# A change to a kernel

A Trainium2 kernel in raw Bass. Each change is traced through the code before it is run; then its result is given, and at the end why.

## The inputs

From the reference program:

~~~python
kernel_name = 'mk_conv_seq_d2_conv_nchw512_0d2925'
_drawn_inputs = setup_inputs
def setup_inputs(seed: int = 0):
    np.random.seed(seed)
    _w = jnp.asarray
    def _rec_inputs():
        import jax
        import jax.numpy as jnp
        _gk = jax.random.key(seed)
        x = 7.22e-05 + 1 * jax.random.normal(jax.random.fold_in(_gk, 1), (4, 512, 64, 64), jnp.float32)
        return x
    x = _rec_inputs()
    def _L0_conv_setup():
        import jax, jax.numpy as jnp
        import numpy as np
        B, C, H, W = (4, 512, 64, 64)
        CI = C // 4
        key = jax.random.key(seed)
        ks = jax.random.split(key, 9)
        s = 1.0 / np.sqrt(C)
        si = 1.0 / np.sqrt(CI)
        return {'x': jax.random.normal(ks[0], (B, C, H, W), dtype=jnp.float32), 'wq': jax.random.uniform(ks[1], (CI, C), jnp.float32, -s, s), 'bq': jax.random.uniform(ks[2], (CI,), jnp.float32, -s, s), 'wk': jax.random.uniform(ks[3], (CI, C), jnp.float32, -s, s), 'bk': jax.random.uniform(ks[4], (CI,), jnp.float32, -s, s), 'wv': jax.random.uniform(ks[5], (CI, C), jnp.float32, -s, s), 'bv': jax.random.uniform(ks[6], (CI,), jnp.float32, -s, s), 'wo': jax.random.uniform(ks[7], (C, CI), jnp.float32, -si, si), 'bo': jax.random.uniform(ks[8], (C,), jnp.float32, -si, si)}
    _L0_conv_all = _L0_conv_setup()
    _L0_conv_in = {k: v for k, v in _L0_conv_all.items() if k in ('wq', 'bq', 'wk', 'bk', 'wv', 'bv', 'wo', 'bo', )}
    del _L0_conv_all
    def _L1_conv_setup():
        import jax, jax.numpy as jnp
        import numpy as np
        CB = 4
        CD = 128
        key = jax.random.key(seed)
        kx, kw = jax.random.split(key)
        x = jax.random.normal(kx, (8, 512, 128, 128), dtype=jnp.float32)
        wc = jax.random.normal(kw, (CB, CD, CD), dtype=jnp.float32) * 0.02
        return {'x': x, 'wc': wc}
    _L1_conv_all = _L1_conv_setup()
    _L1_conv_in = {k: v for k, v in _L1_conv_all.items() if k in ('wc', )}
    del _L1_conv_all
    return {
        "x": x,
        "L0_conv_wq": _L0_conv_in["wq"],
        "L0_conv_bq": _L0_conv_in["bq"],
        "L0_conv_wk": _L0_conv_in["wk"],
        "L0_conv_bk": _L0_conv_in["bk"],
        "L0_conv_wv": _L0_conv_in["wv"],
        "L0_conv_bv": _L0_conv_in["bv"],
        "L0_conv_wo": _L0_conv_in["wo"],
        "L0_conv_bo": _L0_conv_in["bo"],
        "L1_conv_wc": _L1_conv_in["wc"],
    }
def setup_inputs(seed=0):
    import zlib
    import numpy as np
    out = dict(_drawn_inputs(seed))
    spreads = {}
    factors = {'L0_conv_bq': 4.046, 'L0_conv_bk': 8.0, 'L0_conv_bv': 3.607}
    for name, (base, spread) in spreads.items():
        noise = np.random.default_rng([zlib.crc32(name.encode()), seed]).standard_normal(out[name].shape)
        drawn = base * np.exp(spread * noise) if base else spread * noise
        out[name] = jnp.asarray(drawn.astype(out[name].dtype))
    for name, factor in factors.items():
        out[name] = (out[name] * factor).astype(out[name].dtype)
    return out
~~~

## The kernel

This version passes the check below. Parts that the changes do not touch are left out, as marked.

~~~python
import concourse.bass as bass
from concourse import mybir
from contextlib import ExitStack
def attention_conv_kernel(nc: bass.Bass, x: bass.AP, wq: bass.AP, bq: bass.AP, wk: bass.AP,
                          bk: bass.AP, wv: bass.AP, bv: bass.AP, wo: bass.AP, bo: bass.AP,
                          wc: bass.AP, out: bass.AP):
    fp32 = mybir.dt.float32
    fp32r = mybir.dt.float32r
    ALU = mybir.AluOpType
    ACT = mybir.ActivationFunctionType
    AX = mybir.AxisListType
    B, C, H, W = x.shape
    N = H * W
    P = 128
    CT = C // P
    QC = 512
    CHUNKS = N // QC
    PAIRS = N // P // 2
    PT = QC // P
    RING = 4
    SPLIT_AT = PAIRS // 2 - 2
    assert wq.shape[0] == P and wc.shape[1] == P and PAIRS == 2 * CHUNKS and PAIRS >= 8
# ... lines 23 to 25 left out
    with ctx:
        def sb(name, shape, dt=fp32):
            return ctx.enter_context(nc.sbuf_tensor(name, shape, dt))
        def sem(name):
            return ctx.enter_context(nc.semaphore(name))
        wT_hi = sb("wT_hi", [P, 3, CT, P], fp32r)
        wT_lo = sb("wT_lo", [P, 3, CT, P], fp32r)
        M_sb = sb("M_sb", [P, CT, P])
        woM = sb("woM", [P, CT, P])
# ... lines 35 to 37 left out
        bo_c = sb("bo_c", [P, CT])
        y_bias = sb("y_bias", [P, CT])
        ident = sb("ident", [P, P])
        ones = sb("ones", [P, P])
        s_sb = sb("s_sb", [P, PAIRS, 2, QC])
        w_nat = s_sb[:, 0:2, :, :].rearrange("p a b n -> p (a b) n")
        wo_nat = s_sb[:, 2, 0, :].rearrange("p (g c) -> p g c", g=CT)
        x_raw = sb("x_raw", [P, CT, QC])
        xs_hi = sb("xs_hi", [P, CT, QC], fp32r)
        xs_lo = sb("xs_lo", [P, CT, QC], fp32r)
        k_hi = sb("k_hi", [P, N], fp32r)
        k_lo = sb("k_lo", [P, N], fp32r)
        v_nat = sb("v_nat", [P, PAIRS, P])
        v_hi = sb("v_hi", [P, PAIRS, P], fp32r)
        v_lo = sb("v_lo", [P, PAIRS, P], fp32r)
        q_hi = sb("q_hi", [P, QC], fp32r)
        q_lo = sb("q_lo", [P, QC], fp32r)
        p_nat = sb("p_nat", [P, RING, QC])
        p_hi = sb("p_hi", [P, RING, QC], fp32r)
        p_lo = sb("p_lo", [P, RING, QC], fp32r)
        max_sb = sb("max_sb", [P, QC])
        max_col = sb("max_col", [P, PT])
        max_all = sb("max_all", [P, QC])
        sum_sb = sb("sum_sb", [P, QC])
        sum2_sb = sb("sum2_sb", [P, QC])
        rsum_col = sb("rsum_col", [P, PT])
        rsum_all = sb("rsum_all", [P, QC])
        diag = sb("diag", [P, PT, P])
        a_sb = sb("a_sb", [P, QC])
        def bank(name, shape):
            return ctx.enter_context(nc.psum_tensor(name, shape, fp32))
        s_ps = bank("s_ps", [P, 2, 2, QC])
        pv_ps = bank("pv_ps", [P, QC])
        p_ps = bank("p_ps", [P, QC])
# ... lines 72 to 78 stand in the diff
        consts_ready = sem("consts_ready")
        ident_zero = sem("ident_zero")
        m_ready = sem("m_ready")
        setup_ps = sem("setup_ps")
        setup_hi = sem("setup_hi")
        setup_saved = sem("setup_saved")
        xkv_loaded = [sem(f"xkv_loaded{t}") for t in range(CHUNKS)]
        xq_loaded = sem("xq_loaded")
        xy_loaded = sem("xy_loaded")
        y_stored = sem("y_stored")
        xkv_hi = sem("xkv_hi")
        xkv_lo = sem("xkv_lo")
        xkv_used = sem("xkv_used")
        k_ready = sem("k_ready")
        k_hi_done = sem("k_hi_done")
        k_lo_done = sem("k_lo_done")
        v_hi_done = sem("v_hi_done")
        v_lo_done = sem("v_lo_done")
        v_nat_done = sem("v_nat_done")
        xq_hi = sem("xq_hi")
        xq_lo = sem("xq_lo")
        q_ready = sem("q_ready")
        q_hi_done = sem("q_hi_done")
        q_lo_done = sem("q_lo_done")
        s_ready = sem("s_ready")
        s_saved = sem("s_saved")
        max_done = sem("max_done")
        maxt_ready = sem("maxt_ready")
        maxcol_done = sem("maxcol_done")
        maxdiag_done = sem("maxdiag_done")
        maxb_ready = sem("maxb_ready")
        maxb_saved = sem("maxb_saved")
        sub_done = sem("sub_done")
        expn_done = sem("expn_done")
        exps_done = sem("exps_done")
        p_lo_done = sem("p_lo_done")
# ... lines 115 to 120 stand in the diff
        rsumb_ready = sem("rsumb_ready")
        rsum_saved = sem("rsum_saved")
        a_done = sem("a_done")
        y_ready = sem("y_ready")
        y_saved = sem("y_saved")
# ... lines 126 to 132 stand in the diff
            sp.sem_inc(y_stored, START)
            for n, w in enumerate((wq, wk, wv)):
                sp.dma_start(w_nat[:, n, :], w).then_inc(w_loaded, 16)
            sp.dma_start(wo_nat, wo.rearrange("(g p) c -> p g c", p=P)).then_inc(w_loaded, 16)
            sp.dma_start(M_sb[:, :, :], wc.rearrange("g j k -> j g k")).then_inc(w_loaded, 16)
            for column, bias in ((bq_c, bq), (bk_c, bk), (bv_c, bv)):
                sp.dma_start(column[:, :], bias.rearrange("(p a) -> p a", a=1)).then_inc(w_loaded, 16)
            for g in range(CT):
                sp.dma_start(bo_c[:, g:g + 1], bo[g * P:(g + 1) * P].rearrange("(p a) -> p a", a=1))\
                  .then_inc(w_loaded, 16)
            def x_chunk(b, t):
                return x_v[:, bass.ds(b, 1), :, bass.ds(t * QC, QC)].rearrange("p a c n -> p (a c) n")
            def load_kv(b, n):
                sp.dma_start(s_sb[:, 2 * n:2 * n + 2, :, :].rearrange("p a b n -> p (a b) n"),
                             x_chunk(b, n)).then_inc(xkv_loaded[n], 16)
            def load_q(b, t):
                sp.dma_start(x_raw[:, :, :], x_chunk(b, t)).then_inc(xq_loaded, 16)
            def load_y(b, t):
                sp.dma_start(x_raw[:, :, :], x_chunk(b, t)).then_inc(xy_loaded, 16)
            def store(b, t, g):
# ... lines 153 to 184 stand in the diff
            sp.wait_ge(y_stored, START + 16 * B * CHUNKS)
        @block.tensor
        def _(pe):
            pe.sem_inc(q_ready, START)
            pe.wait_ge(w_loaded, 16 * LOADS)
            pe.wait_ge(consts_ready, 2)
            for n in range(3):
                if n:
                    pe.wait_ge(setup_saved, n)
                for c in range(CT):
                    mm = pe.transpose(max_ps[:, c * P:(c + 1) * P], w_nat[:, n, c * P:(c + 1) * P],
                                      ident[:, :])
                mm.then_inc(setup_ps, 1)
            pe.wait_ge(m_ready, 1)
            for g in range(CT):
                pe.wait_ge(setup_saved, 3 + g)
                pe.matmul(max_ps[:, 0:P], wo_nat[:, g, :], M_sb[:, g, :], start=True, stop=True)\
                  .then_inc(setup_ps, 1)
            pe.wait_ge(setup_saved, 3 + CT)
            for g in range(CT):
                pe.matmul(max_ps[:, g:g + 1], woM[:, g, :], bv_c[:, :], start=True, stop=False)
                mm = pe.matmul(max_ps[:, g:g + 1], M_sb[:, g, :], bo_c[:, g:g + 1],
                               start=False, stop=True)
            mm.then_inc(setup_ps, 1)
            pe.wait_ge(setup_saved, SETUP_STEPS)
            def split_product(o, a_lo, a_hi, b_lo, b_hi, start, stop, **more):
                pe.matmul(o, a_lo, b_hi, start=start, stop=False, **more)
                pe.matmul(o, a_hi, b_lo, start=False, stop=False, **more)
                return pe.matmul(o, a_hi, b_hi, start=False, stop=stop, **more)
            def keys_values(t, n):
                u = t % 2
                if t >= 2:
                    pe.wait_ge(k_lo_done, n - 1)
                    pe.wait_ge(v_lo_done, n - 1)
                    pe.wait_ge(v_nat_done, n - 1)
                for c in range(CT):
                    pe.wait_ge(xkv_lo, CT * n + c + 1)
                    x_lo, x_hi = xs_lo[:, c, :], xs_hi[:, c, :]
                    mm = split_product(s_ps[:, u, 0, :], wT_lo[:, 1, c, :], wT_hi[:, 1, c, :], x_lo, x_hi,
                                       start=(c == 0), stop=(c == CT - 1))
                    if c == CT - 1:
                        mm.then_inc(k_ready, 1)
                    for k in range(PT):
                        block_k = slice(k * P, (k + 1) * P)
                        mm = split_product(s_ps[:, u, 1, block_k], x_lo[:, block_k], x_hi[:, block_k],
                                           wT_lo[:, 2, c, :], wT_hi[:, 2, c, :],
                                           start=(c == 0 and k == 0), stop=(c == CT - 1),
                                           skip_group_check=True)
                    mm.then_inc(xkv_used, 1)
            def queries(g):
                for c in range(CT):
                    pe.wait_ge(xq_lo, CT * g + c + 1)
                    mm = split_product(q_ps, wT_lo[:, 0, c, :], wT_hi[:, 0, c, :], xs_lo[:, c, :],
                                       xs_hi[:, c, :], start=(c == 0), stop=(c == CT - 1))
                mm.then_inc(q_ready, 1)
            def scores(p, g):
                if p >= 2:
                    pe.wait_ge(s_saved, PAIRS * g + p - 1)
                for h in range(2):
                    keys = slice((2 * p + h) * P, (2 * p + h + 1) * P)
                    mm = split_product(s_ps[:, p % 2, h, :], k_lo[:, keys], k_hi[:, keys],
                                       q_lo[:, :], q_hi[:, :], start=True, stop=True)
                mm.then_inc(s_ready, 1)
            def values(p, g):
                r = p % RING
                pe.wait_ge(expn_done, PAIRS * g + p + 1)
                pe.matmul(pv_ps[:, :], v_nat[:, p, :], p_nat[:, r, :], start=(p == 0), stop=False)
                pe.wait_ge(p_lo_done, PAIRS * g + p + 1)
                split_product(pv_ps[:, :], v_lo[:, p, :], v_hi[:, p, :], p_lo[:, r, :], p_hi[:, r, :],
                              start=False, stop=(p == LAST)).then_inc(pv_done, 1)
            def max_transpose(g):
                pe.wait_ge(max_done, 2 * PAIRS * (g + 1))
                for k in range(PT):
                    mm = pe.transpose(max_t[:, k, :], max_sb[:, k * P:(k + 1) * P], ident[:, :])
                mm.then_inc(maxt_ready, 1)
            def max_broadcast(g):
                pe.wait_ge(maxdiag_done, g + 1)
# ... lines 262 to 342 stand in the diff
        @block.scalar
        def _(act):
            act.sem_inc(y_saved, START)
            def split_x_kv(t, image, n):
                act.wait_ge(xkv_loaded[t], 16 * (image + 1))
                for c in range(CT):
                    if t:
                        act.wait_ge(xkv_used, CT * (n - 1) + c + 1)
                    act.activation(xs_hi[:, c, :], s_sb[:, 2 * t + c // 2, c % 2, :], ACT.Copy)\
                       .then_inc(xkv_hi, 1)
            def keys_values(t, n):
                u = t % 2
                act.wait_ge(k_ready, n + 1)
                act.activation(k_hi[:, t * QC:(t + 1) * QC], s_ps[:, u, 0, :], ACT.Identity,
                               bias=bk_c[:, :]).then_inc(k_hi_done, 1)
                v_blocks = s_ps[:, u, 1, :].rearrange("p (a h c) -> p a h c", h=2, c=P)
                act.wait_ge(xkv_used, CT * (n + 1))
                act.activation(v_hi[:, 2 * t:2 * t + 2, :], v_blocks[:, :, 1, :], ACT.Copy)\
                   .then_inc(v_hi_done, 1)
                act.activation(v_nat[:, 2 * t:2 * t + 2, :], v_blocks[:, :, 0, :], ACT.Copy)\
                   .then_inc(v_nat_done, 1)
            def split_x(c, g):
                act.wait_ge(xq_loaded, 16 * (g + 1))
                act.activation(xs_hi[:, c, :], x_raw[:, c, :], ACT.Copy).then_inc(xq_hi, 1)
            def queries(g):
                act.wait_ge(q_ready, START + g + 1)
                act.activation(q_hi[:, :], q_ps, ACT.Identity, bias=bq_c[:, :]).then_inc(q_hi_done, 1)
            def scores(p, g, over=None):
                act.wait_ge(s_ready, PAIRS * g + p + 1)
                if over is not None:
                    act.wait_ge(exps_done, PAIRS * over + p + 1)
                act.activation(s_sb[:, p, :, :], s_ps[:, p % 2, :, :], ACT.Copy).then_inc(s_saved, 1)
            def exp_whole(p, g):
                act.wait_ge(sub_done, PAIRS * g + p + 1)
                if p >= RING:
                    act.wait_ge(pv_done, PAIRS * g + p - RING + 1)
                    act.wait_ge(sum_done, PAIRS * g + p - RING + 1)
                act.activation(p_nat[:, p % RING, :], s_sb[:, p, 0, :], ACT.Exp).then_inc(expn_done, 1)
            def exp_split(p, g):
                act.activation(p_hi[:, p % RING, :], s_sb[:, p, 1, :], ACT.Exp)
                if p:
                    act.wait_ge(sum2_done, PAIRS * g + p)
                act.activation(p_ps[:, :], s_sb[:, p, 1, :], ACT.Exp).then_inc(exps_done, 1)
# ... lines 386 to 392 stand in the diff
                        scores(p - 1, g + 1, over=g)
                    exp_split(p, g)
                    if project and SPLIT_AT <= p < SPLIT_AT + CT:
                        split_x(p - SPLIT_AT, g + 2)
                    if renew is not None and p % 2 == 1:
                        t = p // 2
                        if t:
                            keys_values(t - 1, g + 1 + t - 1)
                        split_x_kv(t, renew, g + 1 + t)
                if ahead:
                    scores(LAST, g + 1, over=g)
                if project:
# ... lines 405 to 420 stand in the diff
                for p in range(PAIRS):
                    scores(p, g0)
# ... lines 423 to 439 stand in the diff
        @block.gpsimd
        def _(pool):
            pool.memset(ones[:, :], 1.0).then_inc(consts_ready, 1)
            pool.memset(ident[:, :], 0.0).then_inc(ident_zero, 1)
            pool.wait_ge(ident_zero, 1)
            pool.affine_select(out=ident[:, :], in_=ident[:, :], compare_op=ALU.not_equal, fill=1.0,
                               base=0, pattern=[[-1, P]], channel_multiplier=1).then_inc(consts_ready, 1)
            def split_x(c, g):
                pool.wait_ge(xq_hi, CT * g + c + 1)
                pool.tensor_tensor(xs_lo[:, c, :], x_raw[:, c, :], xs_hi[:, c, :].bitcast(fp32),
                                   ALU.subtract).then_inc(xq_lo, 1)
            def chunk(g, project):
                pool.wait_ge(maxb_saved, g + 1)
                for p in range(PAIRS):
                    pool.tensor_tensor(s_sb[:, p, :, :], s_sb[:, p, :, :],
                                       max_all[:, None, :].broadcast_to([P, 2, QC]), ALU.subtract)\
                        .then_inc(sub_done, 1)
                if project:
                    for c in range(CT):
                        split_x(c, g + 2)
            with pool.Fori(0, B) as b:
                g0 = b * CHUNKS
                for g in (g0, g0 + 1):
                    for c in range(CT):
                        split_x(c, g)
                with pool.Fori(0, CHUNKS - 2) as t:
                    chunk(g0 + t, True)
                chunk(g0 + CHUNKS - 2, False)
                chunk(g0 + CHUNKS - 1, False)
        @block.vector
        def _(dve):
            dve.sem_inc(a_done, START)
            dve.wait_ge(consts_ready, 2)
            dve.wait_ge(w_loaded, 16 * LOADS)
            for g in range(CT):
                add = dve.tensor_tensor(M_sb[:, g, :], M_sb[:, g, :], ident[:, :], ALU.add)
            add.then_inc(m_ready, 1)
            for n in range(3):
                dve.wait_ge(setup_ps, n + 1)
                hi = wT_hi[:, n, :, :].rearrange("p c o -> p (c o)")
                dve.tensor_copy(hi, max_ps[:, :]).then_inc(setup_hi, 1)
                dve.wait_ge(setup_hi, n + 1)
                dve.tensor_tensor(wT_lo[:, n, :, :].rearrange("p c o -> p (c o)"), max_ps[:, :],
                                  hi.bitcast(fp32), ALU.subtract).then_inc(setup_saved, 1)
            for g in range(CT):
                dve.wait_ge(setup_ps, 4 + g)
                dve.tensor_copy(woM[:, g, :], max_ps[:, 0:P]).then_inc(setup_saved, 1)
            dve.wait_ge(setup_ps, 4 + CT)
            dve.tensor_copy(y_bias[:, :], max_ps[:, 0:CT]).then_inc(setup_saved, 1)
            def split_x_kv(t, n):
                for c in range(CT):
                    dve.wait_ge(xkv_hi, CT * n + c + 1)
                    dve.tensor_tensor(xs_lo[:, c, :], s_sb[:, 2 * t + c // 2, c % 2, :],
                                      xs_hi[:, c, :].bitcast(fp32), ALU.subtract).then_inc(xkv_lo, 1)
            def keys_values(t, n):
                u = t % 2
                dve.wait_ge(k_hi_done, n + 1)
                cols = slice(t * QC, (t + 1) * QC)
                dve.scalar_tensor_tensor(out=k_lo[:, cols], in0=s_ps[:, u, 0, :], scalar=bk_c[:, :],
                                         in1=k_hi[:, cols].bitcast(fp32), op0=ALU.add,
                                         op1=ALU.subtract).then_inc(k_lo_done, 1)
                dve.wait_ge(v_hi_done, n + 1)
                dve.wait_ge(v_nat_done, n + 1)
                v_blocks = s_ps[:, u, 1, :].rearrange("p (a h c) -> p a h c", h=2, c=P)
                dve.tensor_tensor(v_lo[:, 2 * t:2 * t + 2, :], v_blocks[:, :, 1, :],
                                  v_hi[:, 2 * t:2 * t + 2, :].bitcast(fp32), ALU.subtract)\
                   .then_inc(v_lo_done, 1)
            def queries(g):
                dve.wait_ge(q_hi_done, g + 1)
# ... lines 509 to 515 stand in the diff
                if p == 0 and h == 0:
                    dve.tensor_copy(max_ps[:, :], tile).then_inc(max_done, 1)
                    return
                dve.wait_ge(max_done, 2 * (PAIRS * g + p) + h)
                to = max_sb if (p == LAST and h == 1) else max_ps
                dve.tensor_tensor(to[:, :], tile, max_ps[:, :], ALU.max).then_inc(max_done, 1)
            def sum_whole(p, g):
                dve.wait_ge(expn_done, PAIRS * g + p + 1)
                tile = p_nat[:, p % RING, :]
                if p == 0:
# ... lines 526 to 533 stand in the diff
                    dve.wait_ge(pv_done, PAIRS * g + p - RING + 1)
                dve.tensor_tensor(p_lo[:, p % RING, :], p_ps[:, :], p_hi[:, p % RING, :].bitcast(fp32),
                                  ALU.subtract).then_inc(p_lo_done, 1)
            def sum_split(p, g):
                if p == 0:
                    dve.tensor_copy(sum2_sb[:, :], p_ps[:, :]).then_inc(sum2_done, 1)
                    return
# ... lines 541 to 546 stand in the diff
                   .then_inc(done, 1)
            def max_columns(g):
                dve.wait_ge(maxt_ready, g + 1)
                dve.tensor_reduce(max_col[:, :], max_t, AX.X, ALU.max).then_inc(maxcol_done, 1)
                dve.wait_ge(maxcol_done, g + 1)
                to_diagonal(max_col, maxdiag_done)
            def rsum_columns(g, ahead):
                dve.wait_ge(sumc_ready, g + 1)
                dve.reciprocal(rsum_col[:, :], sum_ps[:, 0:PT]).then_inc(rsumcol_done, 1)
                dve.wait_ge(rsumcol_done, g + 1)
# ... lines 557 to 608 stand in the diff
_INS = ["x", "L0_conv_wq", "L0_conv_bq", "L0_conv_wk", "L0_conv_bk", "L0_conv_wv", "L0_conv_bv",
        "L0_conv_wo", "L0_conv_bo", "L1_conv_wc"]
def kernel(**inputs):
    import numpy as _np
    import concourse.bacc as _bacc
    from concourse import mybir as _mybir
    from concourse.bass_utils import run_bass_kernel_spmd as _run
    nc = _bacc.Bacc("TRN2", target_bir_lowering=False, num_devices=1)
    arrays, args = {}, []
    for name in _INS:
        a = _np.ascontiguousarray(inputs[name])
        arrays[f"in_{name}_dram"] = a
        args.append(nc.dram_tensor(f"in_{name}_dram", a.shape, _mybir.dt.from_np(a.dtype),
                                   kind="ExternalInput").ap())
    shape = tuple(inputs["x"].shape)
    out = nc.dram_tensor("out_dram", shape, _mybir.dt.float32, kind="ExternalOutput").ap()
    attention_conv_kernel(nc, *args, out)
    r = _run(nc, [arrays], core_ids=[0])
    return r.results[0]["out_dram"]
~~~

## The check

Each version is built for the chip and then run in the instruction-level simulator with its race detector on. The run must end, and the outputs must be finite and agree with the reference within bounds. A version can fail by a data race, a semaphore race, a deadlock, NaN or inf, wrong values, a read of memory that it has not written, or a refusal by the build. The simulator fills memory that was never written with NaN and refuses most reads of bytes that still belong to an earlier tile. The race detector takes semaphore waits and drains, with what follows from them, as order. Queue order serves between TensorE's matmuls and transposes, except in the row-tile case below; on another engine it does not order a compute instruction's write after an earlier compute instruction's read, whatever the distance. It also counts as data races, when nothing orders them, two engines on one PSUM bank and 32-partition quadrant, reads included; two matmuls from different row tiles of one tiling mode into one bank and quadrant; and two Pool instructions in which different Q7 cores both read or both write the same 16 partitions, the cores being counted from each operand's start partition. A wait on an engine's compute instruction covers its earlier compute instructions. Most reads of SBUF or PSUM bytes last written under another tensor's name are refused, padding included.

## Change 1, to the kernel above

~~~diff
--- before.py
+++ after.py
@@ -72,7 +72,7 @@
         sum_ps = bank("sum_ps", [P, QC])
         max_ps = bank("max_ps", [P, QC])
         q_ps = s_ps[:, 0, 0, :]
-        y_ps = [s_ps[:, 0, 1, :], s_ps[:, 1, 0, :], s_ps[:, 1, 1, :], s_ps[:, 0, 0, :]]
+        y_ps = [s_ps[:, 0, 1, :], s_ps[:, 0, 0, :], s_ps[:, 1, 0, :], s_ps[:, 1, 1, :]]
         max_t = max_ps[:, :].rearrange("p (k j) -> p k j", k=PT)
         diag_row = diag[:, :, :].rearrange("p k j -> p (k j)")
         w_loaded = sem("w_loaded")
@@ -115,6 +115,7 @@
         pv_done = sem("pv_done")
         sum_done = sem("sum_done")
         sum2_done = sem("sum2_done")
+        total_done = sem("total_done")
         sumc_ready = sem("sumc_ready")
         rsumcol_done = sem("rsumcol_done")
         rsumdiag_done = sem("rsumdiag_done")
@@ -126,7 +127,8 @@
         SETUP_STEPS = 3 + CT + 1
         LOADS = 5 + 3 + CT
         LAST = PAIRS - 1
-        START = 1
+        MAX_LAG = 5
+        START = CT
         block = ctx.enter_context(nc.Block())
         @block.sync
         def _(sp):
@@ -153,32 +155,43 @@
                 sp.wait_ge(y_saved, START + CT * (g + 1))
                 sp.dma_start(out_v[:, bass.ds(b, 1), :, bass.ds(t * QC, QC)]
                              .rearrange("p a c n -> p (a c) n"), x_raw[:, :, :]).then_inc(y_stored, 16)
-            def image(b, last):
-                g0 = b * CHUNKS
-                sp.wait_ge(y_stored, START + 16 * g0)
+            def first_queries(b, g0):
                 load_q(b, 0)
                 sp.wait_ge(xq_lo, CT * (g0 + 1))
                 load_q(b, 1)
-                with sp.Fori(0, CHUNKS - 2) as t:
+            def image(b, last):
+                g0 = b * CHUNKS
+                sp.wait_ge(xq_lo, CT * (g0 + 2))
+                sp.wait_ge(y_stored, START + 16 * g0)
+                load_q(b, 2)
+                with sp.Fori(1, CHUNKS - 2) as t:
                     g = g0 + t
+                    sp.wait_ge(y_stored, START + 16 * (g - 1))
                     sp.wait_ge(xq_lo, CT * (g + 2))
-                    sp.wait_ge(y_stored, START + 16 * g)
                     load_q(b, t + 2)
                     sp.wait_ge(xq_lo, CT * (g + 3))
-                    load_y(b, t)
-                    store(b, t, g)
+                    load_y(b, t - 1)
+                    store(b, t - 1, g - 1)
                 for t in range(CHUNKS - 2, CHUNKS):
                     g = g0 + t
-                    sp.wait_ge(y_stored, START + 16 * g)
-                    load_y(b, t)
+                    sp.wait_ge(y_stored, START + 16 * (g - 1))
+                    load_y(b, t - 1)
                     if t == CHUNKS - 1 and not last:
                         for n in range(CHUNKS):
                             sp.wait_ge(exps_done, PAIRS * g + 2 * n + 2)
                             load_kv(b + 1, n)
-                    store(b, t, g)
+                    store(b, t - 1, g - 1)
+                g = g0 + CHUNKS - 1
+                sp.wait_ge(y_stored, START + 16 * g)
+                if not last:
+                    first_queries(b + 1, g0 + CHUNKS)
+                    sp.wait_ge(xq_lo, CT * (g0 + CHUNKS + 2))
+                load_y(b, CHUNKS - 1)
+                store(b, CHUNKS - 1, g)
             sp.wait_ge(setup_saved, SETUP_STEPS)
             for n in range(CHUNKS):
                 load_kv(0, n)
+            first_queries(0, 0)
             with sp.Fori(0, B - 1) as b:
                 image(b, False)
             image(B - 1, True)
@@ -262,81 +275,89 @@
                 pe.matmul(max_ps[:, :], ones[:, :], diag_row, start=True, stop=True)\
                   .then_inc(maxb_ready, 1)
             def sum_columns(g):
-                pe.wait_ge(sum_done, PAIRS * (g + 1))
-                pe.wait_ge(sum2_done, PAIRS * (g + 1))
+                pe.wait_ge(total_done, g + 1)
                 for k in range(PT):
-                    queries_k = slice(k * P, (k + 1) * P)
-                    pe.matmul(sum_ps[:, k:k + 1], sum_sb[:, queries_k], ones[:, 0:1],
-                              start=True, stop=False)
-                    mm = pe.matmul(sum_ps[:, k:k + 1], sum2_sb[:, queries_k], ones[:, 0:1],
-                                   start=False, stop=True)
+                    mm = pe.matmul(sum_ps[:, k:k + 1], sum_sb[:, k * P:(k + 1) * P], ones[:, 0:1],
+                                   start=True, stop=True)
                 mm.then_inc(sumc_ready, 1)
             def rsum_broadcast(g):
                 pe.wait_ge(rsumdiag_done, g + 1)
                 pe.matmul(sum_ps[:, :], ones[:, :], diag_row, start=True, stop=True)\
                   .then_inc(rsumb_ready, 1)
-            def chunk(g, ahead, project, renew):
+            def second_layer(c, g):
+                if g is not None:
+                    if c == 0:
+                        pe.wait_ge(xy_loaded, 16 * (g + 1))
+                        pe.wait_ge(a_done, START + g + 1)
+                    pe.matmul(y_ps[c], M_sb[:, c, :], x_raw[:, c, :], start=True, stop=False)
+                    pe.matmul(y_ps[c], woM[:, c, :], a_sb[:, :], start=False, stop=True)\
+                      .then_inc(y_ready, 1)
+            def between(y, maximum, total, projected):
+                second_layer(0, y)
+                if maximum is not None:
+                    max_transpose(maximum)
+                    if projected:
+                        pe.wait_ge(q_lo_done, maximum + 2)
+                if total is not None:
+                    sum_columns(total)
+                second_layer(1, y)
+                if maximum is not None:
+                    pe.wait_ge(s_saved, PAIRS * (maximum + 1))
+                    max_broadcast(maximum)
+                second_layer(2, y)
+                if total is not None:
+                    rsum_broadcast(total)
+                second_layer(3, y)
+            def chunk(g, ahead, project, renew, y):
                 if ahead:
                     pe.wait_ge(q_lo_done, g + 2)
-                    pe.wait_ge(y_saved, START + CT * g)
-                elif renew:
-                    pe.wait_ge(y_saved, START + CT * g)
                 pe.wait_ge(a_done, START + g)
                 for p in range(PAIRS):
                     if ahead:
+                        if p < 2:
+                            pe.wait_ge(y_saved, START + CT * (g - 1 if y else g) - 2 * (1 - p))
                         scores(p, g + 1)
                     if p:
                         values(p - 1, g)
                         if renew and p % 2 == 0:
                             keys_values(p // 2 - 1, g + 1 + p // 2 - 1)
+                if ahead or project:
+                    pe.wait_ge(s_saved, PAIRS * (g + 2) - 1)
                 if project:
-                    pe.wait_ge(s_saved, PAIRS * (g + 2) - 1)
                     queries(g + 2)
                 values(LAST, g)
-                if ahead:
-                    max_transpose(g + 1)
-                sum_columns(g)
                 if renew:
                     keys_values(CHUNKS - 1, g + CHUNKS)
                     pe.wait_ge(k_lo_done, g + 1 + CHUNKS)
                     pe.wait_ge(v_lo_done, g + 1 + CHUNKS)
                     pe.wait_ge(v_nat_done, g + 1 + CHUNKS)
-                if ahead:
-                    pe.wait_ge(s_saved, PAIRS * (g + 2))
-                pe.wait_ge(xy_loaded, 16 * (g + 1))
-                pe.matmul(y_ps[0], M_sb[:, 0, :], x_raw[:, 0, :], start=True, stop=False)
-                if ahead:
-                    max_broadcast(g + 1)
-                pe.matmul(y_ps[1], M_sb[:, 1, :], x_raw[:, 1, :], start=True, stop=False)
-                rsum_broadcast(g)
-                if project:
-                    pe.wait_ge(q_lo_done, g + 3)
-                for c in range(2, CT):
-                    pe.matmul(y_ps[c], M_sb[:, c, :], x_raw[:, c, :], start=True, stop=False)
-                pe.wait_ge(a_done, START + g + 1)
-                for c in range(CT):
-                    pe.matmul(y_ps[c], woM[:, c, :], a_sb[:, :], start=False, stop=True)\
-                      .then_inc(y_ready, 1)
-            def image(b, last):
-                g0 = b * CHUNKS
-                pe.wait_ge(k_lo_done, g0 + CHUNKS)
-                pe.wait_ge(y_saved, START + CT * g0)
+                between(g - 1 if y else None, g + 1 if ahead else None, g, project)
+            def first_scores(g0, y):
                 queries(g0)
                 pe.wait_ge(q_lo_done, g0 + 1)
-                pe.wait_ge(v_lo_done, g0 + CHUNKS)
-                pe.wait_ge(v_nat_done, g0 + CHUNKS)
                 for p in range(PAIRS):
                     scores(p, g0)
                 pe.wait_ge(s_saved, PAIRS * (g0 + 1) - 1)
                 queries(g0 + 1)
-                max_transpose(g0)
-                max_broadcast(g0)
-                with pe.Fori(0, CHUNKS - 2) as t:
-                    chunk(g0 + t, True, True, False)
-                chunk(g0 + CHUNKS - 2, True, False, False)
-                chunk(g0 + CHUNKS - 1, False, False, not last)
+                between(y, g0, None, True)
+            def image(b, last):
+                g0 = b * CHUNKS
+                chunk(g0, True, True, False, False)
+                with pe.Fori(1, CHUNKS - 2) as t:
+                    chunk(g0 + t, True, True, False, True)
+                chunk(g0 + CHUNKS - 2, True, False, False, True)
+                chunk(g0 + CHUNKS - 1, False, False, not last, True)
+                pe.wait_ge(y_saved, START + CT * (g0 + CHUNKS - 1))
+                if not last:
+                    first_scores(g0 + CHUNKS, g0 + CHUNKS - 1)
+                else:
+                    between(g0 + CHUNKS - 1, None, None, False)
             for t in range(CHUNKS):
                 keys_values(t, t)
+            pe.wait_ge(k_lo_done, CHUNKS)
+            pe.wait_ge(v_lo_done, CHUNKS)
+            pe.wait_ge(v_nat_done, CHUNKS)
+            first_scores(0, None)
             with pe.Fori(0, B - 1) as b:
                 image(b, False)
             image(B - 1, True)
@@ -386,7 +407,22 @@
             def max_broadcast(g):
                 act.wait_ge(maxb_ready, g + 1)
                 act.activation(max_all[:, :], max_ps[:, :], ACT.Copy).then_inc(maxb_saved, 1)
-            def chunk(g, ahead, project, renew):
+            def second_layer(c, g):
+                if g is not None:
+                    act.wait_ge(y_ready, CT * g + c + 1)
+                    act.activation(x_raw[:, c, :], y_ps[c], ACT.Gelu, bias=y_bias[:, c:c + 1])\
+                       .then_inc(y_saved, 1)
+            def between(y, maximum, total):
+                second_layer(0, y)
+                second_layer(1, y)
+                if maximum is not None:
+                    max_broadcast(maximum)
+                second_layer(2, y)
+                if total is not None:
+                    act.wait_ge(rsumb_ready, total + 1)
+                    act.activation(rsum_all[:, :], sum_ps[:, :], ACT.Copy).then_inc(rsum_saved, 1)
+                second_layer(3, y)
+            def chunk(g, ahead, project, renew, y):
                 for p in range(PAIRS):
                     exp_whole(p, g)
                     if ahead and p:
@@ -405,16 +441,8 @@
                     queries(g + 2)
                 if renew is not None:
                     keys_values(CHUNKS - 1, g + CHUNKS)
-                if ahead:
-                    max_broadcast(g + 1)
-                act.wait_ge(rsumb_ready, g + 1)
-                act.activation(rsum_all[:, :], sum_ps[:, :], ACT.Copy).then_inc(rsum_saved, 1)
-                for c in range(CT):
-                    act.wait_ge(y_ready, CT * g + c + 1)
-                    act.activation(x_raw[:, c, :], y_ps[c], ACT.Gelu, bias=y_bias[:, c:c + 1])\
-                       .then_inc(y_saved, 1)
-            def image(b, last):
-                g0 = b * CHUNKS
+                between(g - 1 if y else None, g + 1 if ahead else None, g)
+            def first_scores(g0, y):
                 for c in range(CT):
                     split_x(c, g0)
                 queries(g0)
@@ -423,17 +451,25 @@
                     if p < CT:
                         split_x(p, g0 + 1)
                 queries(g0 + 1)
-                max_broadcast(g0)
-                with act.Fori(0, CHUNKS - 2) as t:
-                    chunk(g0 + t, True, True, None)
-                chunk(g0 + CHUNKS - 2, True, False, None)
-                chunk(g0 + CHUNKS - 1, False, False, None if last else b + 1)
+                between(y, g0, None)
+            def image(b, last):
+                g0 = b * CHUNKS
+                chunk(g0, True, True, None, False)
+                with act.Fori(1, CHUNKS - 2) as t:
+                    chunk(g0 + t, True, True, None, True)
+                chunk(g0 + CHUNKS - 2, True, False, None, True)
+                chunk(g0 + CHUNKS - 1, False, False, None if last else b + 1, True)
+                if not last:
+                    first_scores(g0 + CHUNKS, g0 + CHUNKS - 1)
+                else:
+                    between(g0 + CHUNKS - 1, None, None)
             act.wait_ge(setup_saved, SETUP_STEPS)
             for t in range(CHUNKS):
                 split_x_kv(t, 0, t)
                 if t:
                     keys_values(t - 1, t - 1)
             keys_values(CHUNKS - 1, CHUNKS - 1)
+            first_scores(0, None)
             with act.Fori(0, B - 1) as b:
                 image(b, False)
             image(B - 1, True)
@@ -509,7 +545,8 @@
                 dve.scalar_tensor_tensor(out=q_lo[:, :], in0=q_ps, scalar=bq_c[:, :],
                                          in1=q_hi[:, :].bitcast(fp32), op0=ALU.add,
                                          op1=ALU.subtract).then_inc(q_lo_done, 1)
-            def running_max(p, h, g):
+            def running_max(i, g):
+                p, h = divmod(i, 2)
                 if h == 0:
                     dve.wait_ge(s_saved, PAIRS * g + p + 1)
                 tile = s_sb[:, p, h, :]
@@ -526,8 +563,7 @@
                     dve.tensor_copy(sum_ps[:, :], tile).then_inc(sum_done, 1)
                     return
                 dve.wait_ge(sum_done, PAIRS * g + p)
-                to = sum_sb if p == LAST else sum_ps
-                dve.tensor_tensor(to[:, :], tile, sum_ps[:, :], ALU.add).then_inc(sum_done, 1)
+                dve.tensor_tensor(sum_ps[:, :], tile, sum_ps[:, :], ALU.add).then_inc(sum_done, 1)
             def rest_of_split(p, g):
                 dve.wait_ge(exps_done, PAIRS * g + p + 1)
                 if p >= RING:
@@ -541,6 +577,11 @@
                 dve.wait_ge(sum2_done, PAIRS * g + p)
                 dve.tensor_tensor(sum2_sb[:, :], p_ps[:, :], sum2_sb[:, :], ALU.add)\
                    .then_inc(sum2_done, 1)
+            def total(g):
+                dve.wait_ge(sum_done, PAIRS * (g + 1))
+                dve.wait_ge(sum2_done, PAIRS * (g + 1))
+                dve.tensor_tensor(sum_sb[:, :], sum_ps[:, :], sum2_sb[:, :], ALU.add)\
+                   .then_inc(total_done, 1)
             def to_diagonal(column, done):
                 dve.tensor_tensor(diag[:, :, :], ident[:, None, :].broadcast_to([P, PT, P]),
                                   column[:, :, None].broadcast_to([P, PT, P]), ALU.mult)\
@@ -557,52 +598,62 @@
                 if ahead:
                     dve.wait_ge(maxb_ready, g + 2)
                 to_diagonal(rsum_col, rsumdiag_done)
-            def normalise(g):
+            def normalise(g, y):
                 dve.wait_ge(rsum_saved, g + 1)
-                dve.wait_ge(pv_done, PAIRS * (g + 1))
+                if y:
+                    dve.wait_ge(y_ready, CT * g)
                 dve.tensor_tensor(a_sb[:, :], pv_ps[:, :], rsum_all[:, :], ALU.mult).then_inc(a_done, 1)
-            def chunk(g, ahead, project, renew):
+            def chunk(g, ahead, project, renew, y):
+                steps = 0
                 for p in range(PAIRS):
+                    until = min(2 * p, p * (2 * PAIRS - MAX_LAG) // LAST) if ahead else 0
                     sum_whole(p, g)
-                    if ahead and p:
-                        running_max(p - 1, 0, g + 1)
+                    if steps < until:
+                        running_max(steps, g + 1)
+                        steps += 1
                     rest_of_split(p, g)
-                    if ahead and p:
-                        running_max(p - 1, 1, g + 1)
+                    if steps < until:
+                        running_max(steps, g + 1)
+                        steps += 1
                     sum_split(p, g)
                     if renew and p % 2 == 1:
                         t = p // 2
                         if t:
                             keys_values(t - 1, g + 1 + t - 1)
                         split_x_kv(t, g + 1 + t)
+                if renew:
+                    keys_values(CHUNKS - 1, g + CHUNKS)
                 if ahead:
-                    running_max(LAST, 0, g + 1)
-                    running_max(LAST, 1, g + 1)
+                    for i in range(steps, 2 * PAIRS):
+                        running_max(i, g + 1)
+                total(g)
                 if project:
                     queries(g + 2)
                 if ahead:
                     max_columns(g + 1)
-                if renew:
-                    keys_values(CHUNKS - 1, g + CHUNKS)
                 rsum_columns(g, ahead)
-                normalise(g)
+                normalise(g, y)
+            def first_scores(g0):
+                queries(g0)
+                for i in range(2 * PAIRS):
+                    running_max(i, g0)
+                queries(g0 + 1)
+                max_columns(g0)
             def image(b, last):
                 g0 = b * CHUNKS
-                queries(g0)
-                for p in range(PAIRS):
-                    for h in range(2):
-                        running_max(p, h, g0)
-                queries(g0 + 1)
-                max_columns(g0)
-                with dve.Fori(0, CHUNKS - 2) as t:
-                    chunk(g0 + t, True, True, False)
-                chunk(g0 + CHUNKS - 2, True, False, False)
-                chunk(g0 + CHUNKS - 1, False, False, not last)
+                chunk(g0, True, True, False, False)
+                with dve.Fori(1, CHUNKS - 2) as t:
+                    chunk(g0 + t, True, True, False, True)
+                chunk(g0 + CHUNKS - 2, True, False, False, True)
+                chunk(g0 + CHUNKS - 1, False, False, not last, True)
+                if not last:
+                    first_scores(g0 + CHUNKS)
             for t in range(CHUNKS):
                 split_x_kv(t, t)
                 if t:
                     keys_values(t - 1, t - 1)
             keys_values(CHUNKS - 1, CHUNKS - 1)
+            first_scores(0)
             with dve.Fori(0, B - 1) as b:
                 image(b, False)
             image(B - 1, True)
~~~

### Trace

1. Diff in order.
 - `y_ps` is reordered: y0 = s_ps[0,1], y1 = s_ps[0,0] (also `q_ps`), y2 = s_ps[1,0], y3 = s_ps[1,1].
 - `total_done` is new, `MAX_LAG = 5`, and `START` goes from 1 to CT = 4.
 - SP: `first_queries` is split off, and load_y and store run one chunk late.
 - PE: `sum_columns` uses one matmul per column; `second_layer`, `between` and `first_scores` are new; `chunk` loses `elif renew: y_saved` and gains waits at p < 2.
 - ACT: Gelu moves into `between`, one chunk late.
 - DVE: `running_max(i, g)` follows a new schedule, `total` writes `sum_sb`, `normalise` swaps `pv_done` for `y_ready`, and `keys_values` of the last tile moves earlier.

2. Constants: N = 4096, CHUNKS = 8, PAIRS = 16, LAST = 15, PT = 4, CT = 4. Each s_ps[i,j] is 512 fp32, one bank. `START` is added once by the owning engine, and all shown waits on y_saved, y_stored, q_ready and a_done carry `START`. The smallest new wait is chunk 0, p = 0: 4 + 0 - 2 = 2, met by `act.sem_inc(y_saved, START)`. The counts agree.

3. Can y0 overwrite scores still being read? In chunk g, `if ahead or project: pe.wait_ge(s_saved, PAIRS * (g + 2) - 1)` covers pair 14 of g+1, the last in s_ps[0]. y1 shares q_ps; `pe.wait_ge(q_lo_done, maximum + 2)` with maximum = g+1 is g+3, exactly what queries(g+2) yields, and q_lo comes after q_hi. In chunk 6 there is no query, so pair 14 is the last user. y2 and y3 follow `s_saved, PAIRS * (maximum + 1)`, which covers pair 15. Closed by those three waits.

4. Can scores of chunk g overwrite y not yet evacuated? In chunk g with y, the preceding `between` wrote layer g-2, whose total is START + 4(g-1). At p = 0 the wait is that less 2: y0 and y1 read, both in s_ps[0]. At p = 1 it is the full value, freeing s_ps[1]. This explains the reorder. In chunk g0, y False, the preceding `between` wrote g0-1, and the wait uses 4·g0. For chunk g0+1 no layer was written in chunk g0; the value 4·g0 is already met, and s_ps[1] was freed by s_saved before max_broadcast, s_ps[0] by s_saved and q_lo_done.

5. Chunk 7 with renew lost its direct y_saved wait, yet `keys_values(0, g+1)` writes s_ps[0] at p = 2. Who orders it after Gelu of layer g-2? PE waits xkv_lo; that follows xkv_hi, which follows `xkv_loaded[0]`. SP issued that load after `sp.wait_ge(y_stored, START + 16 * (g - 1))`, meaning stores through g-2, the last behind y_saved START + 4(g-1). The chain covers all four banks, s_ps[1] included. Afterwards k_lo_done, v_lo_done and v_nat_done precede `between`. In the last image, renew is false and chunk 6 already waited s_saved fully; xy_loaded implies that the previous layer was saved and stored. Closed.

6. x_raw on SP. For g = g0+1: y_stored START + 16·g0, xq_lo 4(g0+3) (chunk g0+2's x split), load_q(3), xq_lo 4(g0+4), load_y(0), store(0). In the middle, t = 5: load_q(7), load_y(4), store(4). Then t = 6 and 7 load y 5 and 6, each after the earlier store completes. At the end: y_stored for layer g-1, load_q(b+1,0), xq_lo, load_q(b+1,1), xq_lo 4(g0+10), load_y(7). Pool's xq_lo follows ACT's xq_hi, so both readers are covered. Gelu into x_raw[c] waits y_ready, after the matmul that reads it. No two DMAs sharing a semaphore overlap here.

7. Deadlock at an image boundary? PE waits y_saved through layer 6, then `first_scores(g0+8, g0+7)`; its queries need only xq_lo. ACT does split_x, queries and scores before `between`; Pool splits both query chunks after its own chunk 7. y0 then waits xy_loaded, reached once split g0+9 is done at p = 0..3 of ACT's scores. DVE has already done normalise(g0+7), whose y_ready wait is for layer g0+6. No cycle.

8. Ordinary `between`: PE order is y0, max transpose, sum columns, y1, max broadcast, y2, rsum broadcast, y3. ACT order is y0, y1, max copy, y2, rsum copy, y3. DVE order is total, queries, max columns, rsum columns (waits maxb_ready), normalise. `total_done` comes before DVE waits for maxt_ready, so PE's sum_columns is not stuck behind it. Normalise waits for y3 of g-1 after rsum; PE issues it without needing a new a_done. Closed.

9. `running_max`: until = min(2p, 27p//15): p = 1 gives 1, p = 2 gives 3, p = 8 gives 14, p = 15 gives 27; leftovers are 27..31. The rise per p is at most 2, matching two slots. Pair (until-1)//2 is at most p-1, and ACT saves pair p-1 at step p before exp_split(p). Odd i relies on the preceding even step's s_saved wait. Writes to max_ps at i = 0 follow s_saved, which ACT raises after its max_ps copy. Closed.

10. `total`: both sums are waited in full; tensor_tensor takes one PSUM input, which is legal. sum_sb's previous reader PE was covered by sumc_ready. sum2_sb's next overwrite by DVE follows sumc_ready, itself behind total_done, so its write-after-read is ordered. PE writes sum_ps only after total_done. Each column matmul has start=True and stop=True; the Trainium skill's PSUM page says the start clears bits, not data, so earlier columns survive. Value: the same row sum.

11. normalise without pv_done: rsum_saved follows rsumb_ready, a PE instruction after values(LAST), so pv_ps is finished. a_sb overwrite: y_ready ≥ 4g covers the y3 read; for y False, rsum_broadcast follows the whole previous layer on PE. diag: the rsum diagonal waits maxb_ready g+2; the next max diagonal follows rsum_saved. p_ps at exp_split(0) follows ACT's rsumb_ready, behind DVE's last sums. Each of these is ordered.

12. Weighing: no unordered access, cycle or wrong index appears. The riskiest new access is keys_values(0) into s_ps[0] without y_saved, closed by `sp.wait_ge(y_stored, START + 16 * (g - 1))` ahead of load_kv. Left-out lines are a residual risk. The forecast is a pass.

Verdict before the run: it passes the check (chance of passing: 86 in 100).

### Result

The version passed the check.

## Why change 1 passed

A near version failed with a data race:

~~~text
PsumBankConflict: PSUM bank conflict (core 0): PE WRITE(s_ps) and the earlier Activation READ(s_ps) both use PSUM bank 0, partitions 0-31, and nothing orders them: the earlier instruction is Activation instruction #223 and engine PE is only synchronized with Activation instructions through #222.
Prior Instruction I-4647 : ACT Activation wait:S[q_ready]>=R[Activation_tmp_4644] out=[dt.float32r@q_hi_set:[[512, 128], [1, 512]]] in=[dt.float32@s_ps_set:[[2048, 128], [1, 512]], dt.float32@bq_c_set:[[1, 128], [1, 1]], 1, 0] func=ActivationFunctionType.Identity  update:S[q_hi_done]++1
[cut]
~~~

From that version to this one:

~~~diff
--- before.py
+++ after.py
@@ -129,5 +129,5 @@
         LAST = PAIRS - 1
         MAX_LAG = 5
-        START = 1
+        START = CT
         block = ctx.enter_context(nc.Block())
         @block.sync
@@ -293,9 +293,10 @@
                     pe.matmul(y_ps[c], woM[:, c, :], a_sb[:, :], start=False, stop=True)\
                       .then_inc(y_ready, 1)
-            def between(y, maximum, total):
+            def between(y, maximum, total, projected):
                 second_layer(0, y)
                 if maximum is not None:
                     max_transpose(maximum)
-                    pe.wait_ge(q_lo_done, maximum + 1)
+                    if projected:
+                        pe.wait_ge(q_lo_done, maximum + 2)
                 if total is not None:
                     sum_columns(total)
@@ -314,6 +315,6 @@
                 for p in range(PAIRS):
                     if ahead:
-                        if p == 1:
-                            pe.wait_ge(y_saved, START + CT * (g - 1) if y else START + CT * g)
+                        if p < 2:
+                            pe.wait_ge(y_saved, START + CT * (g - 1 if y else g) - 2 * (1 - p))
                         scores(p, g + 1)
                     if p:
@@ -331,5 +332,5 @@
                     pe.wait_ge(v_lo_done, g + 1 + CHUNKS)
                     pe.wait_ge(v_nat_done, g + 1 + CHUNKS)
-                between(g - 1 if y else None, g + 1 if ahead else None, g)
+                between(g - 1 if y else None, g + 1 if ahead else None, g, project)
             def first_scores(g0, y):
                 queries(g0)
@@ -339,5 +340,5 @@
                 pe.wait_ge(s_saved, PAIRS * (g0 + 1) - 1)
                 queries(g0 + 1)
-                between(y, g0, None)
+                between(y, g0, None, True)
             def image(b, last):
                 g0 = b * CHUNKS
@@ -351,5 +352,5 @@
                     first_scores(g0 + CHUNKS, g0 + CHUNKS - 1)
                 else:
-                    between(g0 + CHUNKS - 1, None, None)
+                    between(g0 + CHUNKS - 1, None, None, False)
             for t in range(CHUNKS):
                 keys_values(t, t)
~~~

The easiest place to break is PSUM bank 0. `q_ps = s_ps[:, 0, 0, :]` is also the new `y_ps[1]`. In chunk g, PE issues `queries(g + 2)`; ACT then reads the bank under its `q_ready` wait, and DVE reads it for `q_lo`. Shortly afterwards `second_layer(1, y)` writes it.

With maximum = g+1, the query for g+2 raises `q_lo_done` to g+3, which is `maximum + 2`. The passing version waits for exactly that under `if projected:`. DVE's `queries` first waits for `q_hi_done`, so the one wait covers both reads.

The near version waited `pe.wait_ge(q_lo_done, maximum + 1)`, one query too early. DVE raises `max_done` and `total_done` before its `queries(g + 2)`, so neither orders that read. The message fits: PE WRITE(s_ps) in bank 0 against an Activation read waiting on `q_ready`. The writer is likely `second_layer(1, ...)`, which the message does not name. `scores(0, ...)` is excluded against this read by the `q_lo_done, g + 2` wait at the chunk's start.

The near version also lacked the `y_saved` wait at p = 0, guarding Gelu reads of `s_ps[0]`. That hazard alone is not run.

The rule, two engines on one bank and quadrant with nothing ordering them, comes from the message and the PSUM page. The pass settles nothing about the chip.

The trace in hindsight. The forecast was right. Step 3 decided it: it matched `pe.wait_ge(q_lo_done, maximum + 2)` to g+3, the value that queries(g+2) yields, and placed it before y1 writes the shared bank. Step 4 traced the p < 2 waits correctly, and step 2 gave their smallest value, 4 + 0 - 2 = 2. Step 12 called `keys_values(0)` the riskiest access; the near version's run points to the query bank instead, which step 3 had already closed. The result settles the residual doubt of step 12 about left-out lines for this check.

To carry over. When delayed work is moved into a PSUM bank shared with a projection, count which projection the guarding wait covers: a wait one count low leaves the newest reader of that bank unordered.
